# Q, K and V projections of the later tile pairs moved to rounded high/low operand pairs, with weight splitting on Pool, context splitting on DVE and a two-slot context prefetch

A Trainium2 kernel in raw Bass, reviewed for correctness before it was run.

## The reference

~~~python
import numpy as np
import jax
import jax.numpy as jnp
def _softmax(x, axis=-1):
    return jax.nn.softmax(x, axis=axis)
def _gelu(x):
    return jax.nn.gelu(x, approximate=True)
def _silu(x):
    return jax.nn.silu(x)
def _sigmoid(x):
    return jax.nn.sigmoid(x)
def _layernorm(x, axis=-1, eps=1e-05):
    m = jnp.mean(x, axis=axis, keepdims=True)
    v = jnp.var(x, axis=axis, keepdims=True)
    return (x - m) / jnp.sqrt(v + eps)
def _scatter_add(tgt, idx, src, axis=0):
    return tgt.at[idx].add(src)
def _segment_sum(src, seg, n):
    return jax.ops.segment_sum(src, seg, n)
kernel_name = 'mk_flamingo_gated_d1_seqx_r4_573a83'
def setup_inputs(seed: int=0):
    np.random.seed(seed)
    _w = jnp.asarray
    def _rec_inputs():
        import jax
        import jax.numpy as jnp
        _rk = jax.random.key(seed)
        x = -0.0002928 + 1 * jax.random.normal(jax.random.fold_in(_rk, 1), (16, 128, 256), jnp.float32)
        _lenS = 128 - jax.random.randint(jax.random.fold_in(_rk, 7), (16,), 0, max(1, 128 // 4) + 1, jnp.int32)
        _lenS2 = 128 - jax.random.randint(jax.random.fold_in(_rk, 8), (16,), 0, max(1, 128 // 4) + 1, jnp.int32)
        _ctx_1024P = jax.random.normal(jax.random.fold_in(_rk, 11), (16, 16, 256), jnp.float32)
        _ctx_1024c = jax.random.dirichlet(jax.random.fold_in(_rk, 511), 0.3 * jnp.ones((16,), jnp.float32), (16, 128))
        _ctx_1024t = jnp.einsum('bsk,bkd->bsd', _ctx_1024c, _ctx_1024P)
        _ctx_1024t = _ctx_1024t * jax.lax.rsqrt(jnp.mean(jnp.square(_ctx_1024t)) + 1e-12) * 0.953939
        ctx_1024 = -1.39393e-06 + 0.999914 * (_ctx_1024t + 0.3 * jax.random.normal(jax.random.fold_in(_rk, 611), (16, 128, 256), jnp.float32))
        _g = jax.random.normal(jax.random.fold_in(_rk, 9001), (2, 1), jnp.float32)
        _g = jnp.sign(_g) * jnp.maximum(jnp.abs(_g), 1.0) + (_g == 0) * 1.0
        g_xattn = _g[0]
        g_ffn = _g[1]
        return (x, ctx_1024, g_xattn, g_ffn)
    x, ctx_1024, g_xattn, g_ffn = _rec_inputs()
    def _L0_xattn_setup():
        import jax, jax.numpy as jnp
        import numpy as np
        D_MODEL = 256
        NHEAD = 16
        D_HEAD = D_MODEL // NHEAD
        B, L = (2, 512)
        key = jax.random.key(seed)
        ks = jax.random.split(key, 11)
        s = 1.0 / np.sqrt(D_MODEL)
        return {'Q': jax.random.normal(ks[0], (B, L, D_MODEL), jnp.float32), 'K': jax.random.normal(ks[1], (B, L, D_MODEL), jnp.float32), 'V': jax.random.normal(ks[2], (B, L, D_MODEL), jnp.float32), 'Wq': jax.random.normal(ks[3], (D_MODEL, D_MODEL), jnp.float32) * s, 'bq': jax.random.normal(ks[4], (D_MODEL,), jnp.float32) * 0.01, 'Wk': jax.random.normal(ks[5], (D_MODEL, D_MODEL), jnp.float32) * s, 'bk': jax.random.normal(ks[6], (D_MODEL,), jnp.float32) * 0.01, 'Wv': jax.random.normal(ks[7], (D_MODEL, D_MODEL), jnp.float32) * s, 'bv': jax.random.normal(ks[8], (D_MODEL,), jnp.float32) * 0.01, 'Wo': jax.random.normal(ks[9], (D_MODEL, D_MODEL), jnp.float32) * s, 'bo': jax.random.normal(ks[10], (D_MODEL,), jnp.float32) * 0.01}
    _L0_xattn_all = _L0_xattn_setup()
    _L0_xattn_in = {k: v for k, v in _L0_xattn_all.items() if k in ('Wq', 'bq', 'Wk', 'bk', 'Wv', 'bv', 'Wo', 'bo')}
    del _L0_xattn_all
    def _L0_ffn_setup():
        import jax, jax.numpy as jnp
        import numpy as np
        B, T, D = (2, 256, 256)
        E = 16
        H = 512
        K = 2
        HS = H * 2
        key = jax.random.key(seed)
        ks = jax.random.split(key, 16)
        s = 0.02
        f32 = jnp.float32
        return {'x': jax.random.normal(ks[0], (B, T, D), f32), 'Wg': jax.random.normal(ks[1], (D, E), f32) * s, 'W1': jax.random.normal(ks[2], (E, D, H), f32) * s, 'b1': jax.random.normal(ks[3], (E, H), f32) * s, 'W11': jax.random.normal(ks[4], (E, D, H), f32) * s, 'b11': jax.random.normal(ks[5], (E, H), f32) * s, 'W2': jax.random.normal(ks[6], (E, H, D), f32) * s, 'b2': jax.random.normal(ks[7], (E, D), f32) * s, 'Ws1': jax.random.normal(ks[8], (D, HS), f32) * s, 'bs1': jax.random.normal(ks[9], (HS,), f32) * s, 'Ws11': jax.random.normal(ks[10], (D, HS), f32) * s, 'bs11': jax.random.normal(ks[11], (HS,), f32) * s, 'Ws2': jax.random.normal(ks[12], (HS, D), f32) * s, 'bs2': jax.random.normal(ks[13], (D,), f32) * s}
    _L0_ffn_all = _L0_ffn_setup()
    _L0_ffn_in = {k: v for k, v in _L0_ffn_all.items() if k in ('Wg', 'W1', 'b1', 'W11', 'b11', 'W2', 'b2', 'Ws1', 'bs1', 'Ws11', 'bs11', 'Ws2', 'bs2')}
    del _L0_ffn_all
    return {'x': x, 'ctx_1024': ctx_1024, 'g_xattn': g_xattn, 'g_ffn': g_ffn, 'L0_xattn_Wq': _L0_xattn_in['Wq'], 'L0_xattn_bq': _L0_xattn_in['bq'], 'L0_xattn_Wk': _L0_xattn_in['Wk'], 'L0_xattn_bk': _L0_xattn_in['bk'], 'L0_xattn_Wv': _L0_xattn_in['Wv'], 'L0_xattn_bv': _L0_xattn_in['bv'], 'L0_xattn_Wo': _L0_xattn_in['Wo'], 'L0_xattn_bo': _L0_xattn_in['bo'], 'L0_ffn_Wg': _L0_ffn_in['Wg'], 'L0_ffn_W1': _L0_ffn_in['W1'], 'L0_ffn_b1': _L0_ffn_in['b1'], 'L0_ffn_W11': _L0_ffn_in['W11'], 'L0_ffn_b11': _L0_ffn_in['b11'], 'L0_ffn_W2': _L0_ffn_in['W2'], 'L0_ffn_b2': _L0_ffn_in['b2'], 'L0_ffn_Ws1': _L0_ffn_in['Ws1'], 'L0_ffn_bs1': _L0_ffn_in['bs1'], 'L0_ffn_Ws11': _L0_ffn_in['Ws11'], 'L0_ffn_bs11': _L0_ffn_in['bs11'], 'L0_ffn_Ws2': _L0_ffn_in['Ws2'], 'L0_ffn_bs2': _L0_ffn_in['bs2']}
def reference(x, ctx_1024, g_xattn, g_ffn, L0_xattn_Wq, L0_xattn_bq, L0_xattn_Wk, L0_xattn_bk, L0_xattn_Wv, L0_xattn_bv, L0_xattn_Wo, L0_xattn_bo, L0_ffn_Wg, L0_ffn_W1, L0_ffn_b1, L0_ffn_W11, L0_ffn_b11, L0_ffn_W2, L0_ffn_b2, L0_ffn_Ws1, L0_ffn_bs1, L0_ffn_Ws11, L0_ffn_bs11, L0_ffn_Ws2, L0_ffn_bs2):
    import jax
    import jax.numpy as jnp
    def _L0_xattn_ref(Q, K, V, Wq, bq, Wk, bk, Wv, bv, Wo, bo):
        import jax, jax.numpy as jnp
        import numpy as np
        D_MODEL = 256
        NHEAD = 16
        D_HEAD = D_MODEL // NHEAD
        B, L = (2, 512)
        b, l, _ = Q.shape
        q = (Q @ Wq.T + bq).reshape(b, l, NHEAD, D_HEAD)
        k = (K @ Wk.T + bk).reshape(b, l, NHEAD, D_HEAD)
        v = (V @ Wv.T + bv).reshape(b, l, NHEAD, D_HEAD)
        scale = jnp.asarray(1.0 / np.sqrt(D_HEAD), q.dtype)
        scores = jnp.einsum('bqhd,bkhd->bhqk', q, k) * scale
        attn = jax.nn.softmax(scores, axis=-1)
        out = jnp.einsum('bhqk,bkhd->bqhd', attn, v)
        out = out.reshape(b, l, D_MODEL)
        return out @ Wo.T + bo
    def _L0_ffn_ref(x, Wg, W1, b1, W11, b11, W2, b2, Ws1, bs1, Ws11, bs11, Ws2, bs2):
        import jax, jax.numpy as jnp
        import numpy as np
        B, T, D = (2, 256, 256)
        E = 16
        H = 512
        K = 2
        HS = H * 2
        b, t, d = x.shape
        xf = x.reshape(b * t, d)
        n = xf.shape[0]
        logits = xf @ Wg
        _, topi = jax.lax.top_k(logits, K)
        mask = jnp.zeros((n, E), bool).at[jnp.arange(n)[:, None], topi].set(True)
        gates = jax.nn.softmax(jnp.where(mask, logits, -jnp.inf), axis=-1)
        y = jnp.zeros_like(xf)
        for e in range(E):
            h = jax.nn.silu(xf @ W1[e] + b1[e]) * (xf @ W11[e] + b11[e])
            y = y + (h @ W2[e] + b2[e]) * gates[:, e, None]
        z = jax.nn.silu(xf @ Ws1 + bs1) * (xf @ Ws11 + bs11) @ Ws2 + bs2
        return (y + z).reshape(b, t, d)
    x = x + jnp.tanh(g_xattn[0]) * _L0_xattn_ref(_layernorm(x, axis=-1), ctx_1024, ctx_1024, L0_xattn_Wq, L0_xattn_bq, L0_xattn_Wk, L0_xattn_bk, L0_xattn_Wv, L0_xattn_bv, L0_xattn_Wo, L0_xattn_bo)
    x = x + jnp.tanh(g_ffn[0]) * _L0_ffn_ref(_layernorm(x, axis=-1), L0_ffn_Wg, L0_ffn_W1, L0_ffn_b1, L0_ffn_W11, L0_ffn_b11, L0_ffn_W2, L0_ffn_b2, L0_ffn_Ws1, L0_ffn_bs1, L0_ffn_Ws11, L0_ffn_bs11, L0_ffn_Ws2, L0_ffn_bs2)
    return x
_drawn_inputs = setup_inputs
def setup_inputs(seed=0):
    import zlib
    import numpy as np
    out = dict(_drawn_inputs(seed))
    spreads = {}
    factors = {'L0_xattn_bq': 8.0,
     'L0_xattn_bk': 64.0,
     'L0_xattn_bv': 8.0,
     'L0_xattn_bo': 7.651,
     'L0_ffn_Wg': 3.183,
     'L0_ffn_W1': 3.88,
     'L0_ffn_b1': 8.0,
     'L0_ffn_W11': 3.843,
     'L0_ffn_b11': 8.0,
     'L0_ffn_W2': 3.826,
     'L0_ffn_b2': 4.583,
     'L0_ffn_bs1': 39.689,
     'L0_ffn_bs11': 39.864,
     'L0_ffn_bs2': 3.114}
    for name, (base, spread) in spreads.items():
        noise = np.random.default_rng([zlib.crc32(name.encode()), seed]).standard_normal(out[name].shape)
        drawn = base * np.exp(spread * noise) if base else spread * noise
        out[name] = jnp.asarray(drawn.astype(out[name].dtype))
    for name, factor in factors.items():
        out[name] = (out[name] * factor).astype(out[name].dtype)
    return out
~~~

## The kernel before

This version passed the check below.

Parts that the change does not touch are left out, as marked.

~~~python
from contextlib import ExitStack
import concourse.bass as bass
from concourse import mybir
P = 128
F32 = mybir.dt.float32
F32R = mybir.dt.float32r
I32 = mybir.dt.int32
U32 = mybir.dt.uint32
ALU = mybir.AluOpType
ACT = mybir.ActivationFunctionType
AX = mybir.AxisListType
TILES = 16
D = 256
DC = D // P
CTX = 128
NH = 16
DH = D // NH
HG = P // DH
RT = 2
RH = HG // RT
CW = 2 * DH
E = 16
HID = 512
HC = HID // P
SHID = 1024
SC = SHID // P
HALVES = SHID // HID
EPS = 1e-5
SCALE = DH ** -0.5
PAIRS = TILES // 2
UNITS = 4
TOKENS = TILES * P
TOPK = 2
BLOCKS = (TOPK * TOKENS + E * (P - 1)) // P
ROWS = BLOCKS * P
XBUFS = 4
AHEAD = 6
LOOPED = (BLOCKS - 1 - AHEAD) // 4 * 4
ITEMS = E + 2
USLOTS = 2
WSLOTS = 3
UCOLS = 2 * DC * HID
DCOLS = HC * D
BCOLS = 2 * HID + D
ZROWS = WSLOTS * DCOLS // D
ZDMAS = -(-BLOCKS // ZROWS)
GROUP = 4
PIECES = 2 * (PAIRS - 4)
GATHERS = 8
NEXT_PIECES = 4
PAD = TILES // 2
EARLY = 2 * (PAIRS - 1)
WARM = 10
C_ID, C_TRI, C_ONE, C_HM = 0, P, 2 * P, 3 * P
C_IE = C_HM + HG
C_IB = C_IE + E
C_IT = C_IB + BLOCKS
CONSTS = C_IT + TILES
B_Q, B_K, B_V, B_S1, B_S11 = 0, DC, 2 * DC, 3 * DC, 3 * DC + SC
BIASES = 3 * DC + 2 * SC
def flamingo_layer(nc, x, ctx_t, attn_w, col_bias, bo, g_xattn, g_ffn, w_gate, up_w, down_w, expert_bias,
                   bs2, consts, out):
    es = ExitStack()
    with es:
        def sb(name, shape, dt=F32):
            return es.enter_context(nc.sbuf_tensor(name, shape, dt))
        def sem(name):
            return es.enter_context(nc.semaphore(name))
        sorted_x = nc.dram_tensor("sorted_x", (ROWS, D), F32, kind="Internal").ap()
        sorted_y = nc.dram_tensor("sorted_y", (ROWS, D), F32, kind="Internal").ap()
        big = es.enter_context(nc.psum_tensor("big", [P, 2, 2, 512], F32))
        mid = es.enter_context(nc.psum_tensor("mid", [P, 2, 512], F32))
        work = es.enter_context(nc.psum_tensor("work", [P, 512], F32))
        last = es.enter_context(nc.psum_tensor("last", [P, 512], F32))
# ... lines 75 to 108 left out
        ARENA = 16128
# ... lines 110 to 134 left out
        taken[0] -= (4 * TILES + BLOCKS) * E
        blocks_at = taken[0]
        hb1 = part(2 * HID).rearrange("p (s n) -> p s n", s=2)
        hb11 = part(2 * HID).rearrange("p (s n) -> p s n", s=2)
        gg = part(2 * HID).rearrange("p (s n) -> p s n", s=2)
        gT = part(2 * HID).rearrange("p (s c n) -> p s c n", s=2, c=HC)
        xs = part(XBUFS * D).rearrange("p (s n) -> p s n", s=XBUFS)
        ysb = part(2 * D).rearrange("p (s n) -> p s n", s=2)
        raw = part(2 * UCOLS).rearrange("p (s n) -> p s n", s=2)
        gs_hi = u_hi[:, 0, 0:2 * 512].rearrange("p (s n) -> p s n", s=2)
        gs_lo = u_lo[:, 0, 0:2 * 512].rearrange("p (s n) -> p s n", s=2)
        d_hi, d_lo = u_hi[:, 0, 2 * 512:UCOLS], u_lo[:, 0, 2 * 512:UCOLS]
        zeros = oh[:, 0:PAD, :].rearrange("p t e -> p (t e)")
        last_bank = (last, work, mid[:, 0, :], mid[:, 1, :])
        raw_first = dring[:, 1:WSLOTS, :].rearrange("p s n -> p (s n)")
        yg_a = xf_all[:, :, :].rearrange("p (t k) n -> p t k n", k=TOPK)
        yg_b = arena[:, blocks_at:blocks_at + GATHERS * TOPK * D].rearrange("p (t k n) -> p t k n", t=GATHERS, k=TOPK)
        xfs = sb("xfs", [P, 2, D])
        xfT = sb("xfT", [P, DC, 2 * P])
        wg_pad = sb("wg_pad", [P, DC, P])
        stats = sb("stats", [P, 2, 6])
        mv1 = sb("mv1", [P, 2, 2])
        mv2 = sb("mv2", [P, 2, 2])
        ve1 = sb("ve1", [P, 2])
        ve2 = sb("ve2", [P, 2])
        rs1 = sb("rs1", [P, 2])
        rs2 = sb("rs2", [P, 2])
        nm1 = sb("nm1", [P, 2])
        nm2 = sb("nm2", [P, 2])
        off1 = sb("off1", [P, 2])
        off2 = sb("off2", [P, 2])
        mhalf = sb("mhalf", [P, 1])
        carrier = sb("carrier", [P, 1])
        pool_mark = sb("pool_mark", [P, 1])
        head_mask = sb("head_mask", [P, RH])
        nmax = sb("nmax", [P, 2, HG])
        rsum = sb("rsum", [P, 2, HG])
        rinv = sb("rinv", [P, 2, HG])
        gT_ready = sem("gT_ready")
        kT_ready = sem("kT_ready")
        qT_ready = sem("qT_ready")
        xfT_kept = sem("xfT_kept")
        xfT_ps = sem("xfT_ps")
        xfT_ready = sem("xfT_ready")
        xnT_ps = sem("xnT_ps")
        xnT_ready = sem("xnT_ready")
        xsT_ready = sem("xsT_ready")
        ident_loaded = sem("ident_loaded")
        const_loaded = sem("const_loaded")
        bias_loaded = sem("bias_loaded")
        x_first_loaded = sem("x_first_loaded")
        x_second_loaded = sem("x_second_loaded")
# ... lines 187 to 299 left out
        LAST = PAIRS - 1
        @block.sync
        def _(sp):
            sp.dma_start(x_all[:, 0, :], x[:, 0, :]).then_inc(x_first_loaded, 16)
            sp.dma_start(const[:, C_ID:C_ID + P], consts[:, C_ID:C_ID + P]).then_inc(ident_loaded, 16)
            sp.dma_start(wqkvo[:, 1], attn_w[:, 1]).then_inc(k_w_loaded, 16)
            sp.dma_start(bias[:, :], col_bias).then_inc(bias_loaded, 16)
            sp.dma_start(wqkvo[:, 2], attn_w[:, 2]).then_inc(v_w_loaded, 16)
            sp.dma_start(const[:, C_ID + P:CONSTS], consts[:, C_ID + P:CONSTS]).then_inc(const_loaded, 16)
            sp.dma_start(x_all[:, 2:4, :], x[:, 2:4, :]).then_inc(x_next_loaded, 16)
# ... lines 310 to 315 left out
            def load_raw(i):
                sp.dma_start(raw[:, i % 2, :], up_w[i]).then_inc(raw_odd if i % 2 else raw_even, 16)
            def load_down(i):
                done = w_odd if i % 2 else w_even
                sp.dma_start(dring[:, i % WSLOTS, :], down_w[i]).then_inc(done, 16)
                if 0 < i <= E:
                    sp.dma_start(bring[:, i % WSLOTS, :], expert_bias[i - 1].partition_broadcast(P)).then_inc(done, 16)
            sp.wait_ge(exps_done, 1)
            sp.wait_ge(xs_zero, 1)
            for r in range(0, BLOCKS, ZROWS):
                n = min(ZROWS, BLOCKS - r)
                sp.dma_start(sorted_x[r * P:(r + n) * P, :].rearrange("(p t) n -> p t n", p=P),
                             dring[:, :, :].rearrange("p s (t n) -> p (s t) n", n=D)[:, 0:n, :]).then_inc(zeroed, 16)
            sp.wait_ge(ctx_loaded, 48)
            sp.wait_ge(zeroed, 16 * ZDMAS)
            sp.dma_start(raw_first, up_w[0]).then_inc(raw_first_loaded, 16)
# ... lines 332 to 355 left out
            for i in range(3, ITEMS):
                sp.wait_ge(split_done, i - 1)
                load_raw(i)
                sp.wait_ge(w_odd if i % 2 else w_even, 32 * (i // 2))
                if i == 3:
                    sp.wait_ge(z_ps, TILES)
# ... lines 362 to 370 left out
        def _(pe):
            mm, tr = nc.tensor.matmul, nc.tensor.transpose
            def project_xnT(j, bank=work):
                pe.wait_ge(xn_ready, 2 * j + 2)
                for b in range(2):
                    for c in range(DC):
                        i = tr(bank[:, (2 * c + b) * P:(2 * c + b + 1) * P], xn[:, b, c * P:(c + 1) * P], ident)
                i.then_inc(xnT_ps, 1)
            def project(w, src, done, bank):
                for m in range(DC):
                    for c in range(DC):
                        i = mm(bank[:, m * 2 * P:(m + 1) * 2 * P], wqkvo[:, w, c, m * P:(m + 1) * P], src[:, c, :],
                               start=(c == 0), stop=(c == DC - 1))
                i.then_inc(done, 1)
            def project_k(j):
                pe.wait_ge(ctx_loaded, 16 * j + 16)
                project(1, ctxT_1 if isinstance(j, int) and j == 1 else ctxT, k_ps, work)
            def project_q(j, bank=work):
                pe.wait_ge(xnT_ready, j + 1)
                project(0, xnT, q_ps, bank)
            def project_v(j, bank=work, halves=range(2)):
                src = ctxT_1 if isinstance(j, int) and j == 1 else ctxT
                for b in halves:
                    for c in range(DC):
                        i = mm(bank[:, b * D:(b + 1) * D], src[:, c, b * CTX:(b + 1) * CTX], wqkvo[:, 2, c, :],
                               start=(c == 0), stop=(c == DC - 1))
                if 1 in halves:
                    i.then_inc(v_ps, 1)
            def scores(j, u):
                b, m = divmod(u, 2)
                n = 4 * j + u
                pe.wait_ge(kblk_ready, n + 1)
                if u < DC:
                    pe.wait_ge(qT_ready, DC * j + u + 1)
                if not (isinstance(n, int) and n < 2):
                    pe.wait_ge(exps_done, n - 1)
                for r in range(RT):
                    strip = slice(r * P // RT, (r + 1) * P // RT)
                    i = mm(big[:, u % 2, r, :], qT[strip, m, b * P:(b + 1) * P],
                           kblk[strip, u % 2, :, :].rearrange("p h k -> p (h k)"), start=True, stop=True)
                i.then_inc(scores_ready, 1)
# ... lines 412 to 422 left out
            def weigh_values(j, u, slot):
# ... lines 424 to 433 left out
                i.then_inc(av_ready, 1)
            def project_out(j, b, bank=work):
                pe.wait_ge(heads_copied, 4 * j + 2 * b + 2)
                for m in range(DC):
                    i = mm(bank[:, 0:D], outT[:, 2 * b + m, :], wqkvo[:, 3, m, :], start=(m == 0), stop=(m == DC - 1))
                i.then_inc(o_ps, 1)
            def transpose_xf(j):
                pe.wait_ge(xf_ready, 2 * j + 2)
                for b in range(2):
                    for c in range(DC):
                        i = tr(work[:, (2 * c + b) * P:(2 * c + b + 1) * P], xfs[:, b, c * P:(c + 1) * P], ident)
                i.then_inc(xfT_ps, 1)
            def router(j):
                pe.wait_ge(xfT_ready, j + 1)
                for b in range(2):
                    for c in range(DC):
                        i = mm(work[:, b * P:(b + 1) * P], xfT[:, c, b * P:(b + 1) * P], wg_pad[:, c, :],
                               start=(c == 0), stop=(c == DC - 1))
                i.then_inc(lg_ps, 1)
            def pair(j, slot, ahead, ahead2, behind):
                for u in range(UNITS):
                    if behind and u == 0:
                        pe.wait_ge(lg_taken, j - 1) if not isinstance(j, int) or j > 1 else pe.wait_ge(xnT_ready, j + 2)
                        project_out(j - 1, 0)
                    if u < 2:
                        scores(j, u + 2)
                    elif ahead:
                        scores(j + 1, u - 2)
                    if behind and u == 1:
                        pe.wait_ge(kT_ready, DC * j + 2 * DC) if ahead else pe.wait_ge(o_taken, 2 * j - 1)
                        project_out(j - 1, 1)
                    if not behind and u == 0:
                        pe.wait_ge(v_copied, j + 2)
                        project_xnT(j + 1)
                    if ahead and behind and u == 2:
                        pe.wait_ge(qT_ready, DC * j + 2 * DC)
                        project_v(j + 1)
                    if ahead2 and u == 3:
                        pe.wait_ge(xfT_ready, j) if behind else pe.wait_ge(qT_ready, DC * j + 2 * DC)
                        project_xnT(j + 2)
                    transpose_probs(j, u)
                    if ahead and u == 0:
                        pe.wait_ge(o_taken, 2 * j - 1) if behind else pe.wait_ge(xnT_ready, j + 2)
                        project_k(j + 1)
                    if ahead and u == 1:
                        pe.wait_ge(o_taken, 2 * j) if behind else pe.wait_ge(kT_ready, DC * j + 2 * DC)
                        project_q(j + 1)
                    if behind and u == 2:
                        pe.wait_ge(v_copied, j + 2) if ahead else pe.wait_ge(o_taken, 2 * j)
                        transpose_xf(j - 1)
                    if behind and u == 3:
                        if ahead2:
                            pe.wait_ge(xnT_ready, j + 3)
                        router(j - 1)
                    weigh_values(j, u, slot)
# ... lines 489 to 492 left out
            project_xnT(0, mid[:, 0, :])
            pe.wait_ge(k_w_loaded, 16)
            project_k(0)
            pe.wait_ge(q_w_loaded, 16)
            project_q(0, last)
            pe.wait_ge(v_w_loaded, 16)
            project_v(0, mid[:, 1, :], [0])
            scores(0, 0)
            scores(0, 1)
            project_v(0, mid[:, 1, :], [1])
            pe.wait_ge(kT_ready, DC)
            pe.wait_ge(ctx_loaded, 32)
            project_v(1)
            pe.wait_ge(o_w_loaded, 16)
            pe.wait_ge(const_loaded, 16)
            pe.wait_ge(wg_loaded, 16)
            pair(0, 0, True, True, False)
            pair(1, 1, True, True, True)
            with pe.Fori(1, LAST // 2) as i:
                for q in range(2):
                    pair(2 * i + q, q, True, True, True)
            pair(LAST - 1, 0, True, False, True)
            pair(LAST, 1, False, False, True)
            def shared_up(s, c, halves=range(2)):
                h, g = divmod(s, TILES // GROUP)
                n = HC * s + c
                if n >= 2 and 0 in halves:
                    pe.wait_ge(gsh_ready, n - 1)
                slot = (ITEMS - 1) % USLOTS if h else 0
                x_hi = [xfT_hi[:, k, GROUP * P * g:GROUP * P * (g + 1)] for k in range(DC)]
                x_lo = [xfT_lo[:, k, GROUP * P * g:GROUP * P * (g + 1)] for k in range(DC)]
# ... lines 524 to 559 left out
            pe.wait_ge(onehots_ready, 1)
            mm(mid[:, 1, 0:E], const[:, C_ONE:C_ONE + P], run[:, 0, PAD + TILES - 1, :], start=True, stop=True).then_inc(totals_ps, 1)
            mm(mid[:, 0, 0:E], const[:, C_TRI:C_TRI + P], run[:, 0, PAD + TILES - 1, :], start=True, stop=True).then_inc(rank_ps, 1)
            shared_up(0, 3)
            pe.wait_ge(xfT_kept, 4)
# ... lines 565 to 618 left out
            pe.wait_ge(z_taken, 3 * GROUP)
            def slot(n, q, rows, ahead):
                p = q % 2
                if ahead:
# ... lines 623 to 679 left out
        def _(act):
            act.dma_start(x_all[:, 1, :], x[:, 1, :]).then_inc(x_second_loaded, 16)
            act.dma_start(ctxT, ctx_t[0]).then_inc(ctx_loaded, 16)
            act.dma_start(wqkvo[:, 0], attn_w[:, 0]).then_inc(q_w_loaded, 16)
            act.wait_ge(ctx_loaded, 16)
            act.dma_start(ctxT_1, ctx_t[1]).then_inc(ctx_loaded, 16)
            act.dma_start(wqkvo[:, 3], attn_w[:, 3]).then_inc(o_w_loaded, 16)
            def exps(j, u):
                n = 4 * j + u
# ... lines 689 to 708 left out
            def round_xfT(j):
                act.wait_ge(xfT_ready, j + 1)
                nc.scalar.activation(xfT_hi[:, :, bass.ds(2 * P * j, 2 * P)], xfT[:, :, :], ACT.Copy).then_inc(xfT_hi_kept, 1)
            def norm_xf(j):
                act.wait_ge(ln2_rstd, 2 * j + 2)
                if not (isinstance(j, int) and j < 1):
                    act.wait_ge(xf_kept, 32 * j)
                    act.wait_ge(xfT_ps, j)
                for b in range(2):
                    nc.scalar.activation(xfs[:, b, :], x_all[:, 2 * j + b, :], ACT.Identity, bias=off2[:, b:b + 1],
                                         scale=rs2[:, b:b + 1]).then_inc(xf_ready, 1)
            def norm_xn(j):
                act.wait_ge(ln1_rstd, 2 * j + 2)
                act.wait_ge(xnT_ps, j)
                for b in range(2):
                    nc.scalar.activation(xn[:, b, :], x_all[:, 2 * j + b, :], ACT.Identity, bias=off1[:, b:b + 1],
                                         scale=rs1[:, b:b + 1]).then_inc(xn_ready, 1)
            def load_context(j):
                act.wait_ge(v_ps, j)
                act.dma_start(ctxT, ctx_t[j]).then_inc(ctx_loaded, 16)
            def pair(j, ahead, ahead2, behind, behind2):
                for u in range(UNITS):
                    copy_probs(j, u)
                    if behind2 and u == 0:
                        round_xfT(j - 2)
                    if u < 2:
                        exps(j, u + 2)
                    elif ahead:
                        exps(j + 1, u - 2)
                    copy_heads(j, u)
                    if behind and u == 1:
                        norm_xf(j - 1)
                    if ahead2 and u == 1:
                        norm_xn(j + 2)
                    if u == 2 and ahead2:
                        load_context(j + 2)
            act.wait_ge(bias_loaded, 16)
            exps(0, 0)
            act.wait_ge(gate_in_loaded, 32)
            nc.scalar.activation(tanh_g[:, :], gates_in[:, :], ACT.Tanh).then_inc(tanh_ready, 1)
            exps(0, 1)
            pair(0, True, True, False, False)
            pair(1, True, True, True, False)
            with act.Fori(2, LAST - 1) as j:
                pair(j, True, True, True, True)
            pair(LAST - 1, True, False, True, True)
            pair(LAST, False, False, False, True)
            act.wait_ge(raw_odd, 16)
            for n in range(NEXT_PIECES):
                part = slice(n * UCOLS // NEXT_PIECES, (n + 1) * UCOLS // NEXT_PIECES)
                nc.scalar.activation(u_hi[:, 1, part], raw_first[:, part], ACT.Copy).then_inc(next_hi, 1)
            def shared_silu(s, c):
                n = HC * s + c
                o = B_S1 + HC * (s // (TILES // GROUP)) + c
                act.wait_ge(sh_ps, n + 1)
                if n >= 2:
                    act.wait_ge(gsh_ready, n - 1)
                nc.scalar.activation(sil[:, c % 2, :], big[:, c % 2, 0, :], ACT.Silu, bias=bias[:, o:o + 1]) \
                    .then_inc(silu_ready, 1)
# ... lines 768 to 787 left out
            def store_rows(b, p):
                act.wait_ge(y_ready, b + 1)
                act.dma_start(sorted_y[bass.ds(b * P, P), :], ysb[:, p, :]).then_inc(y_st_odd if p else y_st_even, 16)
            def slot(n, q, rows, store, ahead):
                if rows:
                    load_rows(n + AHEAD, (q + AHEAD) % XBUFS)
# ... lines 794 to 829 left out
        def _(dve):
# ... lines 831 to 837 left out
            def carry():
                v.memset(carrier[:, :], 0.0)
            def norm_var(src, mv, ve, nm, b, done):
                carry()
                link(v.bn_stats(stats[:, b, :], src))
                carry()
                link(v.bn_aggr(mv[:, b, :], stats[:, b, :]))
                if nm is not None:
                    v.tensor_scalar(nm[:, b:b + 1], mv[:, b, 0:1], -1.0, None, ALU.mult)
                v.tensor_scalar(ve[:, b:b + 1], mv[:, b, 1:2], EPS, None, ALU.add).then_inc(done, 1)
            def ln1_stats(j, b):
                if not (isinstance(j, int) and j < 1):
                    dve.wait_ge(ln1_rstd, 2 * j)
                norm_var(x_all[:, 2 * j + b, :], mv1, ve1, None if isinstance(j, int) and j < 2 else nm1, b, ln1_var)
            def ln1_apply(j, b):
# ... lines 853 to 855 left out
                v.tensor_scalar(xn[:, b, :], x_all[:, 2 * j + b, :], mv1[:, b, 0:1], rs1[:, b:b + 1],
                                ALU.subtract, ALU.mult).then_inc(xn_ready, 1)
            def add_attention(j, b, bank=work):
                n = 2 * j + b
                dve.wait_ge(o_ps, n + 1)
# ... lines 861 to 869 left out
            def ln2_apply(j, b):
# ... lines 871 to 874 left out
                v.tensor_scalar(xfs[:, b, :], x_all[:, n, :], mv2[:, b, 0:1], rs2[:, b:b + 1],
                                ALU.subtract, ALU.mult).then_inc(xf_ready, 1)
            def row_max(j, u):
                n = 4 * j + u
# ... lines 879 to 887 left out
            def normalise_upper(j, u):
                dve.wait_ge(rinv_ready, 4 * j + u + 1)
                v.tensor_tensor(probs[:, u % 2, 4:HG, :], probs[:, u % 2, 4:HG, :],
                                rinv[:, u % 2, 4:HG].unsqueeze(2).to_broadcast([P, HG - 4, CTX]), ALU.mult).then_inc(upper_ready, 1)
            def copy_upper(j, u):
                n = 4 * j + u
                dve.wait_ge(av_ready, n)
                dve.wait_ge(pt_ready, 2 * n + 2)
                v.tensor_copy(pT[:, 1, :, :].rearrange("p h q -> p (h q)"), mid[:, 1, :]).then_inc(pt_copied, 1)
            def copy_xnT(j, bank=work):
                dve.wait_ge(xnT_ps, j + 1)
                if not (isinstance(j, int) and j < 1):
                    dve.wait_ge(q_ps, j)
                v.tensor_copy(xnT.rearrange("p c n -> p (c n)"), bank[:, :]).then_inc(xnT_ready, 1)
            def copy_k(j):
                dve.wait_ge(k_ps, j + 1)
                if not (isinstance(j, int) and j < 1):
                    dve.wait_ge(kblk_ready, 4 * j)
                for m in range(DC):
                    v.tensor_scalar(kT[:, m, :], work[:, m * 2 * P:(m + 1) * 2 * P], bias[:, B_K + m:B_K + m + 1], None, ALU.add) \
                        .then_inc(kT_ready, 1)
            def copy_q(j, bank=work):
                dve.wait_ge(q_ps, j + 1)
                if not (isinstance(j, int) and j < 1):
                    dve.wait_ge(scores_ready, 4 * j)
                for m in range(DC):
                    v.tensor_scalar(qT[:, m, :], bank[:, m * 2 * P:(m + 1) * 2 * P], bias[:, B_Q + m:B_Q + m + 1], SCALE,
                                    ALU.add, ALU.mult).then_inc(qT_ready, 1)
            def copy_v(j, slot, bank=work):
                dve.wait_ge(v_ps, j + 1)
                if not (isinstance(j, int) and j < 2):
                    dve.wait_ge(av_ready, 4 * j - 4)
                v.tensor_copy(vpad[:, slot, :, :, :].rearrange("p u (s a) (b c) -> p (u s) (a b) c", a=2, b=2)[:, :, 0::3, :],
                              bank[:, :].rearrange("p (s a c) -> p s a c", a=2, c=DH)).then_inc(v_copied, 1)
            def copy_xfT(j):
                dve.wait_ge(xfT_ps, j + 1)
                if not (isinstance(j, int) and j < 1):
                    dve.wait_ge(lg_ps, j)
                    dve.wait_ge(xfT_kept, j)
                v.tensor_copy(xfT[:, :, :].rearrange("p c n -> p (c n)"), work[:, :]).then_inc(xfT_ready, 1)
            def choose_copy(j):
                dve.wait_ge(lg_ps, j + 1)
                v.tensor_copy(logits[:, :, :], work[:, 0:2 * P].rearrange("p (b e) -> p b e", b=2)[:, :, 0:E]) \
                    .then_inc(lg_taken, 1)
            def choose(j):
                dve.wait_ge(lg_taken, j + 1)
                if not (isinstance(j, int) and j < 1):
                    dve.wait_ge(choice_kept, j if not isinstance(j, int) else min(j, LAST - 1))
                carry()
                for b in range(2):
# ... lines 938 to 992 left out
            def pair(j, slot, ahead, behind, ahead2):
                for u in range(UNITS):
# ... lines 995 to 1008 left out
                    elif ahead:
                        row_inv(j + 1, 0)
                    if not behind and u == 0:
                        copy_xnT(j + 1)
                    if behind and u < 2:
                        ln2_stats(j - 1, u)
                    if ahead2 and u == 0:
                        ln1_stats(j + 2, 0)
                    if ahead and u < 2:
                        (copy_k, copy_q)[u](j + 1)
                    if ahead2 and u == 1:
                        ln1_stats(j + 2, 1)
                    if ahead and behind and u == 2:
                        copy_v(j + 1, 1 - slot)
                    if behind and u == 2:
                        copy_xfT(j - 1)
                    if behind and u == 3:
                        choose_copy(j - 1)
                        choose(j - 1)
            v.memset(oh[:, 0:PAD, :], 0.0).then_inc(warm_zero, 1)
            v.memset(run[:, :, 0:PAD, :], 0.0)
            v.memset(pre[:, :, :], 0.0)
            v.memset(mhalf[:, :], -0.5).then_inc(half_ready, 1)
            v.memset(wg_pad[:, :, :], 0.0).then_inc(wg_zero, 1)
            v.memset(vpad, 0.0).then_inc(vpad_zero, 1)
            dve.wait_ge(x_first_loaded, 16)
            ln1_stats(0, 0)
            dve.wait_ge(x_second_loaded, 16)
            ln1_stats(0, 1)
# ... lines 1038 to 1059 left out
            LINKS = 2 * (2 * 2 + 2 * 2 + 1)
# ... lines 1061 to 1068 left out
            def copy_rows(b, p):
                dve.wait_ge(xs_ps, b + 1)
                if not (isinstance(b, int) and b < 2):
                    dve.wait_ge(up_ps, b - 1)
                v.tensor_copy(xsT_hi[:, p, :], work[:, 0:D]).then_inc(rows_hi, 1)
                dve.wait_ge(rows_hi, b + 1)
                v.tensor_tensor(xsT_lo[:, p, :], work[:, 0:D], xsT_hi[:, p, :], ALU.subtract).then_inc(xsT_ready, 1)
            def shared_hidden(s, chunks):
                for c in chunks:
# ... lines 1078 to 1084 left out
            def add_shared(s, tiles=range(GROUP)):
                h, g = divmod(s, TILES // GROUP)
                for t in tiles:
# ... lines 1088 to 1090 left out
                    if h > 0 and g > 1:
                        dve.wait_ge(combined, min(tile + 1, TILES - GROUP - 1) if g == 2 else tile + 1)
                    bank = last_bank[t] if h > 0 else zbank[t % 2]
                    v.scalar_tensor_tensor(out=x_all[:, tile, :], in0=bank[:, 0:D], scalar=tanh_g[:, 1:2],
# ... lines 1095 to 1111 left out
            count_last().then_inc(onehots_ready, 1)
            v.tensor_tensor(gtmp[:, 0, :], top2[:, 1, :], top2[:, 0, :], ALU.subtract).then_inc(gate_exp_in, 1)
            shared_hidden(0, [2])
            def r3(i):
                return rt[:, i, :].rearrange("p (t e) -> p t e", t=TILES)
            ROUND = float(1 << 23)
            AT = E // 2
# ... lines 1119 to 1183 left out
            def add_out_bias(b, p):
                slot = slot_of(b)
                dve.wait_ge(down_ps, b + 1)
                if not (isinstance(b, int) and b < 2):
                    dve.wait_ge(y_st_odd if p else y_st_even, 8 * (b - p))
                v.tensor_tensor(ysb[:, p, :], mid[:, 1, 0:D], bring[:, slot, 2 * HID:BCOLS], ALU.add).then_inc(y_ready, 1)
            dve.wait_ge(table_ready, 1)
            def slot(n, q, rows, ahead):
                p = q % 2
                if ahead:
# ... lines 1194 to 1213 left out
            def keep_rest(n):
                h, c = divmod(n, HC)
                dve.wait_ge(gs_hi_ready, n + 1)
                v.tensor_tensor(gs_lo[:, n % 2, :], gshT[:, h % 2, c, :], gs_hi[:, n % 2, :], ALU.subtract).then_inc(gs_lo_ready, 1)
            shared_hidden(4, [0])
            add_out_bias(BLOCKS - 1, (BLOCKS - 1) % 2)
# ... lines 1220 to 1252 left out
        def _(pool):
            g = nc.gpsimd
            def rstd1(j, tiles=slice(0, 2)):
                early = isinstance(j, int) and j < 2
                pool.wait_ge(ln1_var, 2 * j + tiles.stop)
# ... lines 1258 to 1265 left out
                i.then_inc(ln1_rstd, n)
            def rstd2(j, tiles=slice(0, 2)):
                late = isinstance(j, int) and j >= LAST - 1
                pool.wait_ge(ln2_var, 2 * j + tiles.stop)
# ... lines 1270 to 1289 left out
            def bias_x(j):
                pool.wait_ge(xn_ready, 2 * j + 2)
                rows = x_all[:, bass.ds(2 * j, 2), :]
                g.tensor_tensor(rows, rows, bo_g.unsqueeze(1).to_broadcast([P, 2, D]), ALU.add).then_inc(x_biased, 1)
            def normalise(j, u):
                n = 4 * j + u
                pool.wait_ge(rinv_ready, n + 1)
                heads = 4 if isinstance(j, int) and j == LAST and u > 0 else HG
                g.tensor_tensor(probs[:, u % 2, 0:heads, :], probs[:, u % 2, 0:heads, :],
                                rinv[:, u % 2, 0:heads].unsqueeze(2).to_broadcast([P, heads, CTX]), ALU.mult).then_inc(probs_ready, 1)
            def keep_xfT(j):
                part = bass.ds(2 * P * j, 2 * P)
                if isinstance(j, int) and j >= LAST - 1:
                    pool.wait_ge(xfT_ready, j + 1)
                    g.tensor_tensor(xfT_hi[:, :, part], xfT[:, :, :],
                                    const[:, C_ONE:C_ONE + 1].unsqueeze(2).to_broadcast([P, DC, 2 * P]),
                                    ALU.mult).then_inc(xfT_hi_kept, 1)
                pool.wait_ge(xfT_hi_kept, j + 1)
                g.tensor_tensor(xfT_lo[:, :, part], xfT[:, :, :], xfT_hi[:, :, part], ALU.subtract).then_inc(xfT_kept, 1)
            def keep_choice(j):
                pool.wait_ge(choice_ready, j + 1)
                part = bass.ds(2 * j, 2)
                g.tensor_copy(top2[:, :, part], top8[:, :, 0:TOPK].rearrange("p b k -> p k b"))
                g.tensor_copy(idxf[:, :, part], idx8[:, :, 0:TOPK].rearrange("p b k -> p k b")).then_inc(choice_kept, 1)
            def split(before, source, slot, part, parts):
                n = bass.ds(part * (UCOLS // parts), UCOLS // parts)
                g.tensor_copy(u_hi[:, slot, n], source[:, n]).then_inc(hi_done, 1)
                pool.wait_ge(hi_done, before + 1)
                ins = g.tensor_tensor(u_lo[:, slot, n], source[:, n], u_hi[:, slot, n], ALU.subtract)
                if isinstance(part, int) and part == parts - 1:
                    ins.then_inc(split_done, 1)
            def pair(j, ahead, behind, ahead2, behind2, split_first=False):
                def piece(n):
                    pool.wait_ge(raw_first_loaded, 16)
                    split(2 * (j - 2) + n, raw_first, 0, 2 * (j - 2) + n, PIECES)
                for u in range(UNITS):
                    if u == 0:
                        spread_keys(j, UNITS - 1)
                        if split_first:
                            piece(0)
                    elif ahead:
                        spread_keys(j + 1, u - 1)
                    if u < UNITS - 1:
                        normalise(j, u + 1)
                    elif ahead:
                        normalise(j + 1, 0)
                    if isinstance(j, int) and j == LAST and u < 2:
                        rstd2(j - 1, slice(u, u + 1))
                    elif behind and u == 1:
                        rstd2(j - 1)
                    if behind2 and u == 0:
                        keep_xfT(j - 2)
                        keep_choice(j - 2)
                    if ahead2 and u == 1:
                        rstd1(j + 2)
                    if u == 2:
                        bias_x(j)
                        if split_first:
                            piece(1)
            g.memset(dring[:, :, :], 0.0).then_inc(xs_zero, 1)
            pool.wait_ge(half_ready, 1)
            for b in range(2):
                rstd1(0, slice(b, b + 1))
            pool.wait_ge(const_loaded, 16)
            g.tensor_tensor(head_mask[:, :], const[:, C_HM:C_HM + RH], const[:, C_HM + RH:C_HM + HG], ALU.add).then_inc(mask_ready, 1)
            pool.wait_ge(mask_ready, 1)
            spread_keys(0, 0)
            spread_keys(0, 1)
            spread_keys(0, 2)
            rstd1(1)
            pool.wait_ge(bo_loaded, 16)
            pool.wait_ge(tanh_ready, 1)
# ... lines 1362 to 1390 left out
            def split_expert(i, slot):
                pool.wait_ge(raw_odd if slot else raw_even, 8 * i + (8 if slot else 0))
                end = pool.value_load(blk_end[0:1, bass.ds(i - USLOTS - 1, 1)], min_val=1, max_val=BLOCKS)
                pool.wait_ge(up_ps, end)
# ... lines 1395 to 1404 left out
            for t in range(0, TILES, GROUP):
                rows = x_all[:, t:t + GROUP, :]
                g.tensor_tensor(rows, rows, bs2_bc[:, :].unsqueeze(1).to_broadcast([P, GROUP, D]), ALU.add).then_inc(bs2_added, 1)
            pool.wait_ge(up_ps, BLOCKS)
            pool.wait_ge(w_odd, 32 * (ITEMS // 2 - 1) + 16)
            g.tensor_copy(d_hi, dring[:, (ITEMS - 1) % WSLOTS, :]).then_inc(d_hi_done, 1)
            pool.wait_ge(d_hi_done, 1)
            g.tensor_tensor(d_lo, dring[:, (ITEMS - 1) % WSLOTS, :], d_hi, ALU.subtract).then_inc(d_split, 1)
            pool.wait_ge(y_st_even, 16 * ((BLOCKS + 1) // 2))
            pool.wait_ge(y_st_odd, 16 * (BLOCKS // 2))
# ... lines 1415 to 1422 left out
def kernel(x, ctx_1024, g_xattn, g_ffn, L0_xattn_Wq, L0_xattn_bq, L0_xattn_Wk, L0_xattn_bk, L0_xattn_Wv, L0_xattn_bv,
# ... lines 1424 to 1427 left out
    from concourse.bass_utils import run_bass_kernel_spmd
    def rows(w):
        w = np.asarray(w)
        return w.reshape(w.shape[0] // P, P, w.shape[1]).transpose(1, 0, 2)
# ... lines 1432 to 1464 left out
    for name, a in ins.items():
        arrays[f"{name}_dram"] = a = np.ascontiguousarray(a)
        args.append(nc.dram_tensor(f"{name}_dram", a.shape, mybir.dt.from_np(a.dtype), kind="ExternalInput").ap())
    args.append(nc.dram_tensor("out_dram", (P, TILES, D), F32, kind="ExternalOutput").ap())
# ... lines 1469 to 1472 left out
~~~

## The change

From tile pair 3 onward the Q, K and V projections stop using plain fp32 operands. Each operand is split into a rounded high part and a remainder, and three accumulating matmuls (hi·hi, hi·lo, lo·hi) replace one. Pool splits the three weight matrices during pairs 0 and 1 into the still unused slot 1 of `u_hi`/`u_lo`. DVE splits the context and the transposed normalised input, the latter into `xsT_hi`/`xsT_lo`. To give DVE time to split, contexts now alternate between `ctxT` and `ctxT_1` and are fetched at the start of a pair, and the transpose of the pair after next moves ahead of the scores.

~~~diff
--- before.py
+++ after.py
@@ -50,8 +50,10 @@
 NEXT_PIECES = 4
 PAD = TILES // 2
 EARLY = 2 * (PAIRS - 1)
 WARM = 10
+ROUNDED = 3
+WR = 3 * DC * D
 C_ID, C_TRI, C_ONE, C_HM = 0, P, 2 * P, 3 * P
 C_IE = C_HM + HG
 C_IB = C_IE + E
 C_IT = C_IB + BLOCKS
@@ -143,8 +145,11 @@
         raw = part(2 * UCOLS).rearrange("p (s n) -> p s n", s=2)
         gs_hi = u_hi[:, 0, 0:2 * 512].rearrange("p (s n) -> p s n", s=2)
         gs_lo = u_lo[:, 0, 0:2 * 512].rearrange("p (s n) -> p s n", s=2)
         d_hi, d_lo = u_hi[:, 0, 2 * 512:UCOLS], u_lo[:, 0, 2 * 512:UCOLS]
+        wr_hi, wr_lo = [u[:, 1, 0:WR].rearrange("p (w c n) -> p w c n", w=3, c=DC) for u in (u_hi, u_lo)]
+        ctx_hi, ctx_lo = [u[:, 1, WR:UCOLS].rearrange("p (c n) -> p c n", c=DC) for u in (u_hi, u_lo)]
+        xnT_hi, xnT_lo = xsT_hi[:, :, :], xsT_lo[:, :, :]
         zeros = oh[:, 0:PAD, :].rearrange("p t e -> p (t e)")
         last_bank = (last, work, mid[:, 0, :], mid[:, 1, :])
         raw_first = dring[:, 1:WSLOTS, :].rearrange("p s n -> p (s n)")
         yg_a = xf_all[:, :, :].rearrange("p (t k) n -> p t k n", k=TOPK)
@@ -170,8 +175,13 @@
         nmax = sb("nmax", [P, 2, HG])
         rsum = sb("rsum", [P, 2, HG])
         rinv = sb("rinv", [P, 2, HG])
         gT_ready = sem("gT_ready")
+        w_hi_done = sem("w_hi_done")
+        w_split = sem("w_split")
+        ctx_hi_done = sem("ctx_hi_done")
+        ctx_split = sem("ctx_split")
+        xnT_hi_done = sem("xnT_hi_done")
         kT_ready = sem("kT_ready")
         qT_ready = sem("qT_ready")
         xfT_kept = sem("xfT_kept")
         xfT_ps = sem("xfT_ps")
@@ -381,20 +391,43 @@
                     for c in range(DC):
                         i = mm(bank[:, m * 2 * P:(m + 1) * 2 * P], wqkvo[:, w, c, m * P:(m + 1) * P], src[:, c, :],
                                start=(c == 0), stop=(c == DC - 1))
                 i.then_inc(done, 1)
+            def rounded(j):
+                return not isinstance(j, int) or j >= ROUNDED
+            def project_rounded(w, hi, lo, done):
+                for m in range(DC):
+                    for c in range(DC):
+                        bank = work[:, m * 2 * P:(m + 1) * 2 * P]
+                        w_hi, w_lo = wr_hi[:, w, c, m * P:(m + 1) * P], wr_lo[:, w, c, m * P:(m + 1) * P]
+                        mm(bank, w_hi, hi[:, c, :], start=(c == 0), stop=False)
+                        mm(bank, w_hi, lo[:, c, :], start=False, stop=False)
+                        i = mm(bank, w_lo, hi[:, c, :], start=False, stop=(c == DC - 1))
+                i.then_inc(done, 1)
             def project_k(j):
-                pe.wait_ge(ctx_loaded, 16 * j + 16)
-                project(1, ctxT_1 if isinstance(j, int) and j == 1 else ctxT, k_ps, work)
+                if rounded(j):
+                    pe.wait_ge(ctx_split, j - ROUNDED + 1)
+                    project_rounded(1, ctx_hi, ctx_lo, k_ps)
+                else:
+                    pe.wait_ge(ctx_loaded, 16 * j + 16)
+                    project(1, ctxT_1 if j == 1 else ctxT, k_ps, work)
             def project_q(j, bank=work):
                 pe.wait_ge(xnT_ready, j + 1)
-                project(0, xnT, q_ps, bank)
+                if rounded(j):
+                    project_rounded(0, xnT_hi, xnT_lo, q_ps)
+                else:
+                    project(0, xnT, q_ps, bank)
             def project_v(j, bank=work, halves=range(2)):
                 src = ctxT_1 if isinstance(j, int) and j == 1 else ctxT
                 for b in halves:
                     for c in range(DC):
-                        i = mm(bank[:, b * D:(b + 1) * D], src[:, c, b * CTX:(b + 1) * CTX], wqkvo[:, 2, c, :],
-                               start=(c == 0), stop=(c == DC - 1))
+                        o, rows = bank[:, b * D:(b + 1) * D], slice(b * CTX, (b + 1) * CTX)
+                        if rounded(j):
+                            mm(o, ctx_hi[:, c, rows], wr_hi[:, 2, c, :], start=(c == 0), stop=False)
+                            mm(o, ctx_hi[:, c, rows], wr_lo[:, 2, c, :], start=False, stop=False)
+                            i = mm(o, ctx_lo[:, c, rows], wr_hi[:, 2, c, :], start=False, stop=(c == DC - 1))
+                        else:
+                            i = mm(o, src[:, c, rows], wqkvo[:, 2, c, :], start=(c == 0), stop=(c == DC - 1))
                 if 1 in halves:
                     i.then_inc(v_ps, 1)
             def scores(j, u):
                 b, m = divmod(u, 2)
@@ -454,8 +487,11 @@
                 for u in range(UNITS):
                     if behind and u == 0:
                         pe.wait_ge(lg_taken, j - 1) if not isinstance(j, int) or j > 1 else pe.wait_ge(xnT_ready, j + 2)
                         project_out(j - 1, 0)
+                    if behind and ahead2 and u == 3:
+                        pe.wait_ge(xfT_ready, j)
+                        project_xnT(j + 2)
                     if u < 2:
                         scores(j, u + 2)
                     elif ahead:
                         scores(j + 1, u - 2)
@@ -467,10 +503,10 @@
                         project_xnT(j + 1)
                     if ahead and behind and u == 2:
                         pe.wait_ge(qT_ready, DC * j + 2 * DC)
                         project_v(j + 1)
-                    if ahead2 and u == 3:
-                        pe.wait_ge(xfT_ready, j) if behind else pe.wait_ge(qT_ready, DC * j + 2 * DC)
+                    if ahead2 and not behind and u == 3:
+                        pe.wait_ge(qT_ready, DC * j + 2 * DC)
                         project_xnT(j + 2)
                     transpose_probs(j, u)
                     if ahead and u == 0:
                         pe.wait_ge(o_taken, 2 * j - 1) if behind else pe.wait_ge(xnT_ready, j + 2)
@@ -507,8 +543,9 @@
             pe.wait_ge(const_loaded, 16)
             pe.wait_ge(wg_loaded, 16)
             pair(0, 0, True, True, False)
             pair(1, 1, True, True, True)
+            pe.wait_ge(w_split, 3)
             with pe.Fori(1, LAST // 2) as i:
                 for q in range(2):
                     pair(2 * i + q, q, True, True, True)
             pair(LAST - 1, 0, True, False, True)
@@ -722,13 +759,15 @@
                 act.wait_ge(xnT_ps, j)
                 for b in range(2):
                     nc.scalar.activation(xn[:, b, :], x_all[:, 2 * j + b, :], ACT.Identity, bias=off1[:, b:b + 1],
                                          scale=rs1[:, b:b + 1]).then_inc(xn_ready, 1)
-            def load_context(j):
-                act.wait_ge(v_ps, j)
-                act.dma_start(ctxT, ctx_t[j]).then_inc(ctx_loaded, 16)
-            def pair(j, ahead, ahead2, behind, behind2):
+            def load_context(j, slot):
+                act.wait_ge(v_ps, j - 1)
+                act.dma_start(ctxT_1 if slot else ctxT, ctx_t[j]).then_inc(ctx_loaded, 16)
+            def pair(j, slot, ahead, ahead2, behind, behind2):
                 for u in range(UNITS):
+                    if u == 0 and ahead2:
+                        load_context(j + 2, slot)
                     copy_probs(j, u)
                     if behind2 and u == 0:
                         round_xfT(j - 2)
                     if u < 2:
@@ -739,21 +778,20 @@
                     if behind and u == 1:
                         norm_xf(j - 1)
                     if ahead2 and u == 1:
                         norm_xn(j + 2)
-                    if u == 2 and ahead2:
-                        load_context(j + 2)
             act.wait_ge(bias_loaded, 16)
             exps(0, 0)
             act.wait_ge(gate_in_loaded, 32)
             nc.scalar.activation(tanh_g[:, :], gates_in[:, :], ACT.Tanh).then_inc(tanh_ready, 1)
             exps(0, 1)
-            pair(0, True, True, False, False)
-            pair(1, True, True, True, False)
-            with act.Fori(2, LAST - 1) as j:
-                pair(j, True, True, True, True)
-            pair(LAST - 1, True, False, True, True)
-            pair(LAST, False, False, False, True)
+            pair(0, 0, True, True, False, False)
+            pair(1, 1, True, True, True, False)
+            with act.Fori(1, LAST // 2) as i:
+                for q in range(2):
+                    pair(2 * i + q, q, True, True, True, True)
+            pair(LAST - 1, 0, True, False, True, True)
+            pair(LAST, 1, False, False, False, True)
             act.wait_ge(raw_odd, 16)
             for n in range(NEXT_PIECES):
                 part = slice(n * UCOLS // NEXT_PIECES, (n + 1) * UCOLS // NEXT_PIECES)
                 nc.scalar.activation(u_hi[:, 1, part], raw_first[:, part], ACT.Copy).then_inc(next_hi, 1)
@@ -897,9 +935,21 @@
             def copy_xnT(j, bank=work):
                 dve.wait_ge(xnT_ps, j + 1)
                 if not (isinstance(j, int) and j < 1):
                     dve.wait_ge(q_ps, j)
-                v.tensor_copy(xnT.rearrange("p c n -> p (c n)"), bank[:, :]).then_inc(xnT_ready, 1)
+                if isinstance(j, int) and j < ROUNDED:
+                    v.tensor_copy(xnT.rearrange("p c n -> p (c n)"), bank[:, :]).then_inc(xnT_ready, 1)
+                    return
+                v.tensor_copy(xnT_hi.rearrange("p c n -> p (c n)"), bank[:, :]).then_inc(xnT_hi_done, 1)
+                dve.wait_ge(xnT_hi_done, j - ROUNDED + 1)
+                v.tensor_tensor(xnT_lo.rearrange("p c n -> p (c n)"), bank[:, :], xnT_hi.rearrange("p c n -> p (c n)"),
+                                ALU.subtract).then_inc(xnT_ready, 1)
+            def round_context(j, slot):
+                dve.wait_ge(ctx_loaded, 16 * j + 16)
+                v.tensor_copy(ctx_hi, ctxT_1 if slot else ctxT).then_inc(ctx_hi_done, 1)
+            def keep_context(j, slot):
+                dve.wait_ge(ctx_hi_done, j - ROUNDED + 1)
+                v.tensor_tensor(ctx_lo, ctxT_1 if slot else ctxT, ctx_hi, ALU.subtract).then_inc(ctx_split, 1)
             def copy_k(j):
                 dve.wait_ge(k_ps, j + 1)
                 if not (isinstance(j, int) and j < 1):
                     dve.wait_ge(kblk_ready, 4 * j)
@@ -1019,10 +1069,14 @@
                     if ahead2 and u == 1:
                         ln1_stats(j + 2, 1)
                     if ahead and behind and u == 2:
                         copy_v(j + 1, 1 - slot)
+                    if behind and ahead2 and u == 2:
+                        round_context(j + 2, slot)
                     if behind and u == 2:
                         copy_xfT(j - 1)
+                    if behind and ahead2 and u == 2:
+                        keep_context(j + 2, slot)
                     if behind and u == 3:
                         choose_copy(j - 1)
                         choose(j - 1)
             v.memset(oh[:, 0:PAD, :], 0.0).then_inc(warm_zero, 1)
@@ -1317,8 +1371,12 @@
                 pool.wait_ge(hi_done, before + 1)
                 ins = g.tensor_tensor(u_lo[:, slot, n], source[:, n], u_hi[:, slot, n], ALU.subtract)
                 if isinstance(part, int) and part == parts - 1:
                     ins.then_inc(split_done, 1)
+            def split_projection(n, before):
+                g.tensor_copy(wr_hi[:, n], wqkvo[:, n]).then_inc(w_hi_done, 1)
+                pool.wait_ge(w_hi_done, before + 1)
+                g.tensor_tensor(wr_lo[:, n], wqkvo[:, n], wr_hi[:, n], ALU.subtract).then_inc(w_split, 1)
             def pair(j, ahead, behind, ahead2, behind2, split_first=False):
                 def piece(n):
                     pool.wait_ge(raw_first_loaded, 16)
                     split(2 * (j - 2) + n, raw_first, 0, 2 * (j - 2) + n, PIECES)
@@ -1345,8 +1403,17 @@
                     if u == 2:
                         bias_x(j)
                         if split_first:
                             piece(1)
+                    if isinstance(j, int) and j == 0 and u == 2:
+                        pool.wait_ge(k_w_loaded, 16)
+                        split_projection(1, 0)
+                    if isinstance(j, int) and j == 1 and u == 0:
+                        pool.wait_ge(q_w_loaded, 16)
+                        split_projection(0, 1)
+                    if isinstance(j, int) and j == 1 and u == 2:
+                        pool.wait_ge(v_w_loaded, 16)
+                        split_projection(2, 2)
             g.memset(dring[:, :, :], 0.0).then_inc(xs_zero, 1)
             pool.wait_ge(half_ready, 1)
             for b in range(2):
                 rstd1(0, slice(b, b + 1))
~~~

## The check

The check is the build for the chip, then a run in the instruction-level simulator with its race detector on. The run must end, and the outputs must be finite and agree with the reference within bounds. The ways it can end:

A. it passes
B. a data race: two accesses to the same memory (SBUF, PSUM or DRAM) that nothing orders, a PSUM bank conflict among them
C. a semaphore race: a wait that different increments can meet, or an increment or clear that is not ordered with a wait and can change what the wait sees
D. deadlock or hang: instructions wait on each other for ever, whether the build finds the cycle, the simulator stops, or the run times out
E. NaN or inf turns up in an output or on the way
F. wrong values: finite, but they differ from the reference by more than the check allows
G. a read of memory that was never written or still holds another tile's data, or an access out of bounds
H. the build refuses the kernel: no space, an operand or instruction that the hardware rules do not allow, or a check of the builder such as low-precision accumulation
I. the chip stops the program with an error

## The review, before the run

**Context loads and `ctx_loaded` (least trusted).** All context DMAs add 16 to one semaphore. The prologue keeps one in flight: `act.wait_ge(ctx_loaded, 16)` stands before the load of `ctx_t[1]`. The old `load_context(j)` waited `v_ps >= j`. For context 2 that meant `project_v(1)`, which PE runs after `pe.wait_ge(ctx_loaded, 32)`, so context 1 had landed before load 2 was issued.

The new code waits `act.wait_ge(v_ps, j - 1)` at u == 0.
- Context 2, in `pair(0)`: the wait is `v_ps >= 1`, raised by `project_v(0, mid[:, 1, :], [1])`. PE issues that before its wait for 32. ACT's earlier `exps(0, 0)` and `exps(0, 1)` depend only on context 0. Load 2 can therefore be in flight together with load 1, and PE's wait for 32 can be met by increments of load 2 while `ctxT_1` is incomplete.
- Context 3, in `pair(1)`: the wait is `v_ps >= 2`, from `project_v(1)`. The PE wait for 48 is in `project_k(2)`, at u == 0 of PE's `pair(1)` after `transpose_probs`. ACT has seen nothing later than that. The waits for 48 on PE and SP can be met by load 3.
- Context 4 onward: `round_context(3, 1)` waits for 64 on DVE at u == 2 of pair 1. ACT's `exps(2, 1)` should depend on DVE's later row maximum, so the steady state looks ordered.

The Trainium skill's DMA page says that two DMAs in flight on one semaphore make an intermediate wait ambiguous, and that completion is not FIFO per issuing engine. The rest of the kernel respects this with `raw_odd`/`raw_even`, `w_odd`/`w_even` and `y_st_odd`/`y_st_even`. No line closes this for loads 1/2 and 2/3.

**Overwriting context slots: safe.** `ctxT` is reused for context 2 after `v_ps >= 1`, and K(0) precedes V(0) on PE. K(1) runs after V(1), so `v_ps >= 2` alone does not cover it. ACT has, however, passed `copy_heads(0, 0)`, whose `av_ready` follows `project_k(1)`. Later reuse waits for V(j), which follows K(j) on PE and, from j = 3, `ctx_split`. Whether `ctxT_1` shares storage with another buffer is not shown.

**`ctx_hi`/`ctx_lo`: safe.** `copy_v(j + 1)` waits for V(j+1) before `round_context(j + 2)` overwrites. Waits on `ctx_hi_done` and `ctx_split` at `j - ROUNDED + 1` give 1 for j = 3, with one increment per context.

**Weights: safe.** Three splits raise `w_hi_done` to 1, 2, 3. PE waits `w_split` 3 before its loop, whose first projection is j = 3. Pool reaches its third split without needing anything PE does after `pair(1)`.

**Slot 1 reuse: safe.** 1536 weight columns plus 512 context columns make exactly `UCOLS` = 2048. ACT overwrites slot 1 only after `pair(LAST)`, whose PE signals follow V(LAST).

**`xnT_hi`/`xnT_lo`: safe.** `q_ps >= j` protects the previous readers, `xnT_hi_done` orders the subtract, and `xnT_ready` fires only on the low part. `copy_rows` comes later on DVE.

**`work` bank and PE order: safe.** The moved `project_xnT(j + 2)` still waits `xfT_ready >= j`, and `router` waits `xnT_ready`. DVE's visible work up to `copy_xfT` needs scores issued at PE's u == 2 or earlier, so there is no visible cycle.

**Accumulation and shapes: safe.** Each region starts once at c == 0 and closes at c == 1 before the next region of the bank starts. The 2×256 views match. ACT's loop i = 1, 2 with q = 0, 1 covers pairs 2 to 5 as before.

**Numerics.** Only the lo·lo term is dropped, and the router stays on its former path. A flipped top-2 choice is unlikely.

Chances: A 16%, B 9%, C 67%, D 3%, E 0.5%, F 1.5%, G 1%, H 1.5%, I 0.5%.

Forecast: C

## The result

The version failed with a semaphore race.

~~~text
SemaphoreRace: Activation (I-4168) increments semaphore 121:ctx_loaded from 32 to 48 and is not ordered after PE (I-434)'s wait for it >= 32, which can be met by Activation (I-4144) (incremented it to 32) and also by this update: on hardware the wait may pass after either.
~~~

## The repair

A later version passed the same check. Against the failing version:

~~~diff
--- before.py
+++ after.py
@@ -755,23 +755,23 @@
                     nc.scalar.activation(xfs[:, b, :], x_all[:, 2 * j + b, :], ACT.Identity, bias=off2[:, b:b + 1],
                                          scale=rs2[:, b:b + 1]).then_inc(xf_ready, 1)
             def norm_xn(j):
                 act.wait_ge(ln1_rstd, 2 * j + 2)
                 act.wait_ge(xnT_ps, j)
                 for b in range(2):
                     nc.scalar.activation(xn[:, b, :], x_all[:, 2 * j + b, :], ACT.Identity, bias=off1[:, b:b + 1],
                                          scale=rs1[:, b:b + 1]).then_inc(xn_ready, 1)
             def load_context(j, slot):
-                act.wait_ge(v_ps, j - 1)
+                act.wait_ge(k_ps, j)
                 act.dma_start(ctxT_1 if slot else ctxT, ctx_t[j]).then_inc(ctx_loaded, 16)
             def pair(j, slot, ahead, ahead2, behind, behind2):
                 for u in range(UNITS):
-                    if u == 0 and ahead2:
+                    if u == 1 and ahead2:
                         load_context(j + 2, slot)
                     copy_probs(j, u)
                     if behind2 and u == 0:
                         round_xfT(j - 2)
                     if u < 2:
                         exps(j, u + 2)
                     elif ahead:
                         exps(j + 1, u - 2)
                     copy_heads(j, u)
~~~

## Which parts matter

Each of these was run through the same check:

- only the part of the repair at lines 764 to 764 (from `act.wait_ge(v_ps, j - 1)`) of the failing version: passed the check
- only the part of the repair at lines 768 to 768 (from `if u == 0 and ahead2:`) of the failing version: passed the check

## Why

`ctx_loaded` counts every context load, 16 per DMA. ACT's prologue loads `ctx_t[0]` (to 16). It then executes `act.wait_ge(ctx_loaded, 16)` and loads `ctx_t[1]` (to 32). The next context load in ACT's order is `load_context(2, 0)` in `pair(0, 0, True, True, False, False)`, and it raises the count to 48. By that count I-4144 in the message is the load of context 1 and I-4168 is the load of context 2.

Two lines cause the fault together:
- `act.wait_ge(v_ps, j - 1)`, which for j = 2 asks only for `v_ps >= 1`;
- `if u == 0 and ahead2:`, which puts the load ahead of everything else ACT does in the pair.

The first increment of `v_ps` comes from `project_v(0, mid[:, 1, :], [1])`. In PE's order this stands before both of PE's waits for 32: the prologue's `pe.wait_ge(ctx_loaded, 32)`, and `pe.wait_ge(ctx_loaded, 16 * j + 16)` in `project_k(1)`. ACT's earlier `exps(0, 0)` and `exps(0, 1)` need scores that PE also issues before those waits. Nothing makes ACT wait until context 1 is known to have landed. Loads 1 and 2 can be in flight at once, and either can supply increments that carry PE past 32. The message says that PE's wait may pass after either update.

Before the change, the load stood at `u == 2` behind `act.wait_ge(v_ps, j)`. For j = 2 that needs `project_v(1)`, which PE issues after its first wait for 32. The change moved the load earlier and weakened its wait in one step.

The repair changes two lines, and the runs show that each one alone passes.

**`act.wait_ge(k_ps, j)`.** For j = 2 this waits for `project_k(1)`, which PE reaches only after both waits for 32. For j = 3 it waits for `project_k(2)`, behind the wait for 48. From j = 4 on it waits for `project_k(j - 1)`. That needs `ctx_split`, hence `keep_context`, hence `round_context`'s `dve.wait_ge(ctx_loaded, 16 * j + 16)`. The semaphore therefore stands at its full 16j before load j is issued, on every trip, and at most one context load is in flight. This is a cure that can be read from the printed lines.

**`if u == 1 and ahead2:`.** With `act.wait_ge(v_ps, j - 1)` kept, ACT first passes `copy_heads(j, 0)`. The body of `copy_heads` is left out. If it waits for `av_ready`, it follows `weigh_values(j, 0)`, which in PE's `pair` comes after `project_k(j + 1)` and its wait. That gives the same order for loads 2 and 3. The passing run agrees with it, though the chain itself runs through lines not printed.

The two lines are thus two independent ways to order the same event, and nothing shown suggests that either merely silences the check. The operand splitting, `split_projection`, `round_context`, the `xnT_hi`/`xnT_lo` path and the moved `project_xnT` are the same in both versions and have nothing to do with this failure.

Two things stay open. The evidence does not say which of PE's two waits for 32 is I-434; both lie on the unordered side. The tool message shows one error, so whether load 3 would also have been reported against the waits for 48 is unknown. By the code, `v_ps >= 2` at `u == 0` leaves that case equally open.

## On a chip

It could do harm. The Trainium skill's DMA page says each participating DMA engine adds its own increment, so early completions of load 2 can fill the count to 32 while part of load 1 is outstanding, and it reports stale reads of this kind on trn2. PE could then compute K(1) or V(1) from an incomplete `ctxT_1`, giving wrong values; no run on a chip is shown, so how often this would occur here is unknown.

## The review in hindsight

The forecast was right and named the pair in the tool's message: "Load 2 can therefore be in flight together with load 1, and PE's wait for 32 can be met by increments of load 2". The deciding step was to put real numbers into `v_ps >= j - 1`. The review found the `project_v` call that raises it and noted that this call precedes PE's wait. It also compared with the old `v_ps >= j`, which had carried the order.

One small gap: it left the steady state at "looks ordered", resting on a row maximum whose lines are not printed. Much of a fuller chain is visible. In PE's `pair`, `pe.wait_ge(xfT_ready, j)` at `u == 3` precedes `scores(j + 1, u - 2)`. `copy_xfT(j - 1)`, which raises that count, follows `round_context(j + 2, slot)` on DVE. ACT's `exps` of those scores precedes the next pair's load; the wait inside `exps` is hidden, and so are the lines of the row maximum between the scores and `exps`.

It also mentions only the first of PE's two waits for 32; `project_k(1)` holds the second. That does not alter the verdict.

## What to carry to other kernels

When a prefetch is moved earlier or its guard is relaxed, check two things separately: that the old contents of the slot are no longer needed, and, where a wait takes the count between the two, that the previous DMA on the same semaphore is known to have landed before the next is issued. A guard such as `v_ps >= j - 1` can satisfy the first and drop the second. With one semaphore for a stream of loads and a wait for each load's own count, find for each load, the first few included, a chain from a wait for the full previous count to its issue. Otherwise give each slot in flight its own semaphore, as the Trainium skill's DMA page advises, and make the same check within each slot.
